# A change to a kernel

A Trainium2 kernel in raw Bass. Each change is traced through the code before it is run; then its result is given, and at the end why.

## The inputs

From the reference program:

~~~python
kernel_name = 'mk_seq_postln_d2_jaxref_r4_d88a14'
~~~

The reference program's inputs, by name, type and shape:

~~~text
L0_attn_x: float32 [4, 2048, 256]
L0_attn_Wq: float32 [256, 256]
L0_attn_bq: float32 [256]
L0_attn_Wk: float32 [256, 256]
L0_attn_bk: float32 [256]
L0_attn_Wv: float32 [256, 256]
L0_attn_bv: float32 [256]
L0_attn_Wo: float32 [256, 256]
L0_attn_bo: float32 [256]
L0_attn_orf: float32 [64, 16]
L0_ffn_w_gate: float32 [704, 256]
L0_ffn_w_up: float32 [704, 256]
L0_ffn_w_down: float32 [256, 704]
L1_attn_wq: float32 [256, 256]
L1_attn_wk_a: float32 [64, 256]
L1_attn_wk_b: float32 [256, 64]
L1_attn_wv_a: float32 [64, 256]
L1_attn_wv_b: float32 [256, 64]
L1_attn_wo: float32 [256, 256]
L1_ffn_w_router: float32 [256, 8]
L1_ffn_wi: float32 [8, 256, 1024]
L1_ffn_wo: float32 [8, 1024, 256]
~~~

## The kernel

This version passes the check below. Parts that the changes do not touch are left out, as marked.

~~~python
from collections import Counter
from contextlib import ExitStack
from itertools import chain
import numpy as np
import concourse.bass as bass
from concourse import mybir
F32 = mybir.dt.float32
BF16 = mybir.dt.bfloat16
I32 = mybir.dt.int32
U32 = mybir.dt.uint32
ALU = mybir.AluOpType
ACT = mybir.ActivationFunctionType
AX = mybir.AxisListType.X
P = 128
# ... lines 15 to 30 left out
def keys_order(b):
# ... lines 32 to 34 left out
    for C in range(4 * b, 4 * b + 4):
        ahead = made(C + 1) if C % 4 < 3 else []
        for j in range(4):
            n = 4 * C + j
            yield [("phi", n)] + [("kv", n - 2)] * (n % 16 > 1)
# ... lines 40 to 49 left out
        C = 4 * b + c
        for ht in range(2):
            yield [("q", C, ht)]
        yield [("fq", C), ("nq", C)]
        for ht in range(2):
# ... lines 55 to 67 left out
        for name, C in (u[:2] for u in units if u[0] in behind):
# ... lines 69 to 84 left out
def inputs_order(G):
    for step in (("qx", G), ("xa", G), ("xb", G, 0), ("xb", G, 1), ("xb", G, 2), ("xb", G, 3)):
# ... lines 87 to 371 left out
def program(nc, t, ctx):
    plan = make_plan()
    at, a_no, d_no = {}, {}, {}
    before = {s: {} for s in ("num", "o", "wt")}
# ... lines 376 to 378 left out
        at[step] = times[step[0]]
# ... lines 380 to 383 left out
    def sb(name, shape, dt=F32):
        return ctx.enter_context(nc.sbuf_tensor(name, shape, dt))
    def sem(name):
        return ctx.enter_context(nc.semaphore(name))
    def dram(name, shape, dt=F32):
        return nc.dram_tensor(name, shape, dt, kind="Internal").ap()
    ps = ctx.enter_context(nc.psum_tensor("ps", [P, 4096], F32))
    bank = lambda i, n=1: ps[:, 512 * i:512 * (i + n)]
# ... lines 392 to 401 left out
    def take(name, shape, dt=F32):
        n = int(np.prod(shape[1:]))
        words = n if dt in (F32, I32, U32) else (n + 1) // 2
        with ExitStack() as place:
            if top[0]:
                place.enter_context(nc.sbuf_tensor(f"below_{name}", [P, top[0]], F32))
            v = place.enter_context(nc.sbuf_tensor(name, shape, dt))
        top[0] += (words + 7) // 8 * 8
        assert top[0] <= WORDS, (name, top[0])
        return v[tuple(slice(None) for _ in shape)]
# ... lines 412 to 421 left out
    kT = [take(f"kT{i}", [P, 2, 512]) for i in range(2)]
# ... lines 423 to 426 left out
    Wblk = take("Wblk", [P, 512])
    n8 = take("n8", [P, 8])
# ... lines 429 to 434 left out
    k2 = [take(f"k2{i}", [P, 2, 512]) for i in range(2)]
    qT = [take(f"qT{i}", [P, 2, 512]) for i in range(2)]
    q2 = take("q2", [P, 2, 512])
    va = [take(f"va{i}", [P, 4, 16, 32]) for i in range(2)]
    ns = [take(f"ns{i}", [P, 4, 16]) for i in range(2)]
    phi = [take(f"phi{i}", [P, 1024]) for i in range(3)]
# ... lines 441 to 446 left out
    bf = phi[0].bitcast(BF16)
    vq = [v.rearrange("p a b c -> p (a b c)").rearrange("p (a b) -> p a b", a=4) for v in va]
    way = ({"q2": q2, "stk": stk, "m2": m2, "sr": sr, "rB": rB, "phq": phq, "banks": (4, 5, 7)},
           {"q2": k2[0], "stk": bf[:, 0:512], "m2": bf[:, 512:1024], "sr": phi[1][:, 0:512], "rB": phi[1][:, 512:1024],
# ... lines 451 to 552 left out
    h3 = [take(f"h3{i}", [P, 8, 160]) for i in range(2)]
    assert top[0] <= low_pb + 4096
    top[0] = stack_at + 4096
    xr.append(take("xr0", [P, 10, 256]))
    er = take("er", [P, 6, 256])
    assert top[0] <= mxr_at, (top[0], mxr_at)
    top[0] = low3
    xr.append(take("xr1", [P, 10, 256]))
    assert top[0] <= hi3 + 1024
    top[0] = hi3 + 1024
    ypar.append(take("ypar0", [P, 5, 256]))
    assert top[0] <= route_at
    top[0] = mxr_at
    yT = take("yT", [P, 2, 640])
    top[0] = 0
    ypar.append(take("ypar1", [P, 10, 256]))
    half = lambda buf, g, f: buf[g][:, 5 * f:5 * f + 5, :] if g else buf[0]
    wi, wo = [], []
    for e, o in enumerate((0, 8192, 24576, stack_at, 4096, 12288, 16384, 28672)):
        top[0] = o
        wi.append(take(f"wi_e{e}", [P, 2, 1024]))
        wo.append(take(f"wo_e{e}", [P, 8, 256]))
    eo = [dram(f"eo{g}", (SLOTS + 1, D)) for g in range(2)]
    x1d = dram("x1d", (8192, D))
    x2d = dram("x2d", (8192, D))
    qd = dram("qd", (4, 6, 256, 2048), BF16)
    kd = dram("kd", (4, 6, 256, 2048), BF16)
    vdr = dram("vdr", (4, 16, 4, P, P))
    rd = dram("rd", (4, 512))
    (pe_k, pe_v, pe_kn, pe_phi, pe_kv, pe_kvt, pe_q, pe_nq, pe_pq, pe_den, pe_num, pe_o, pe_wt, pe_tt, pe_up,
     pe_dn, pe_fold, pe_A, pe_D, pe_V, pe_xt, pe_eu, pe_ed) = (sem(n) for n in (
        "pe_k", "pe_v", "pe_kn", "pe_phi", "pe_kv", "pe_kvt", "pe_q", "pe_nq", "pe_pq", "pe_den", "pe_num", "pe_o",
        "pe_wt", "pe_tt", "pe_up", "pe_dn", "pe_fold", "pe_A", "pe_D", "pe_V", "pe_xt", "pe_eu", "pe_ed"))
    (act_k, act_kn, act_phi, act_kvs, act_q, act_nq, act_pq, act_wq, act_wt, act_xa, act_ha, act_tt, act_up, act_norm, act_fold, act_A,
     act_Ob, act_r2, act_xt, act_eu, act_ed, act_v, pe_bo) = (sem(n) for n in (
        "act_k", "act_kn", "act_phi", "act_kvs", "act_q", "act_nq", "act_pq", "act_wq", "act_wt", "act_xa", "act_ha", "act_tt", "act_up", "act_norm",
        "act_fold", "act_A", "act_Ob", "act_r2", "act_xt", "act_eu", "act_ed", "act_v", "pe_bo"))
    (dve_setup, dve_phi, dve_kvt, dve_nq, dve_rec, dve_at, dve_o, dve_bn, dve_ag, dve_norm,
     dve_wq, dve_qx, dve_qh, dve_rh, dve_up, dve_da, dve_D, dve_mx, dve_den, dve_vst, dve_tri,
     dve_route, dve_r1, dve_rM, dve_slots, dve_mix) = (sem(n) for n in (
        "dve_setup", "dve_phi", "dve_kvt", "dve_nq", "dve_rec", "dve_at", "dve_o",
        "dve_bn", "dve_ag", "dve_norm", "dve_wq", "dve_qx", "dve_qh", "dve_rh", "dve_up", "dve_da", "dve_D", "dve_mx",
        "dve_den", "dve_vst", "dve_tri", "dve_route", "dve_r1", "dve_rM", "dve_slots", "dve_mix"))
    (pool_setup, pool_res, pool_k2, pool_phi, pool_q, pool_pq, pool_eps, pool_eps1, pool_rstd, pool_shift, dve_wr, pool_qx,
     pool_ps, pool_R2, pool_at) = (sem(n) for n in (
        "pool_setup", "pool_res", "pool_k2", "pool_phi", "pool_q", "pool_pq", "pool_eps",
        "pool_eps1", "pool_rstd", "pool_shift", "dve_wr", "pool_qx", "pool_ps", "pool_R2", "pool_at"))
    (ld_ident, ld_k, ld_v, ld_n, ld_orf, ld_q, ld_o, ld_selq, ld_w, ld_l1, ld_l2, ld_xc, ld_eb, ld_route, ld_rows, ld_at, ld_pk, ld_den) = (
        sem(n) for n in ("ld_ident", "ld_k", "ld_v", "ld_n", "ld_orf", "ld_q", "ld_o", "ld_selq", "ld_w", "ld_l1",
                         "ld_l2", "ld_xc", "ld_eb", "ld_route", "ld_rows", "ld_at", "ld_pk", "ld_den"))
    st_clear, st_x1, st_x2, st_parts, st_rd = (sem(n) for n in ("st_clear", "st_x1", "st_x2", "st_parts", "st_rd"))
    ld_x = [sem(f"ld_x{i}") for i in range(8)]
    ld_xk, ld_xq, ld_qk, ld_gp = (
        [sem(f"{n}{i}") for i in range(2)]
        for n in ("ld_xk", "ld_xq", "ld_qk", "ld_gp"))
    ld_ones = [sem(f"ld_ones{i}") for i in range(2)]
    st_vst = [sem(f"st_vst{i}") for i in range(3)]
    ld_qm = [sem(f"ld_qm{i}") for i in range(4)]
    ld_we = [sem(f"ld_we{i}") for i in range(8)]
    ld_gx, st_of, st_fin, pool_of, dve_iv, pe_yt, act_yt = (
        sem(n) for n in ("ld_gx", "st_of", "st_fin", "pool_of", "dve_iv", "pe_yt", "act_yt"))
    st_er = [sem(f"st_er{i}") for i in range(6)]
    a_of = lambda *step: a_no[step]
    d_of = lambda *step: d_no[step]
    beside_ffn = lambda step: step[0] in ("pt", "pa", "px", "pp", "pv") and step[1] == 0
    a_bank = lambda step: bank(6 if beside_ffn(step) else (a_no[step] - 1) % 3)
    beside_experts = lambda step: d_no[step] > d_no["phase3",]
    d_banks = lambda step: bank(2 * (d_no[step] % 2), 2) if d_no[step] <= EARLY else bank((6 + d_no[step] % 2) if beside_experts(step) else 4 + 2 * ((d_no[step] - 1) % 2), 2 if step[0] == "M" else 1)
    stats_at, norm_at, mix_at = {}, {}, {}
    for step in plan:
        if step[0] in ("st0", "st1", "st2", "yp"):
            stats_at[step] = len(stats_at) + 1
        if step[0] in ("ap0", "ap2", "yn"):
            norm_at[step] = len(norm_at) + 1
        if step[0] in ("yw", "yp"):
            mix_at[step] = len(mix_at) + 1
    Q, QH = 5, 7
    def prepared(w, b):
        w.wait_ge(st_parts, 96 * 8 * (b + 1))
        for i in range(3):
# ... lines 633 to 638 stand in the diff
            return eng.matmul(out, a, b, start=start, stop=stop, skip_group_check=skip)
        def tr(out, a, n=P):
            return eng.transpose(out, a, ident[0:n, 0:n])
        def k(C, ht):
            i, o = C % 2, k_bank(C, ht)
            w.wait_ge(ld_k, 32)
            w.wait_ge(ld_xk[i], 16 * (C // 2 + 1))
            if C < 4:
                if ht and C:
                    w.wait_ge(act_kn, at["kn", C - 1])
                elif C:
                    w.wait_ge(act_k, at["k", C - 1, 0])
            elif ht:
                w.wait_ge(act_k, at["k", C, 0])
            elif C % 4:
                w.wait_ge(act_kn, at["kn", C - 1])
            else:
                w.wait_ge(dve_kvt, C // 4)
            mm(o, WT["k"][:, 0, ht * P:(ht + 1) * P], xk[i][:, 0, :], True, False)
            mm(o, WT["k"][:, 1, ht * P:(ht + 1) * P], xk[i][:, 1, :], False, True).then_inc(pe_k, 1)
        def v(C, g):
            i = C % 2
            w.wait_ge(ld_v, 16)
            if C < 4:
                if C:
                    w.wait_ge(act_v, at["v", C - 1, g])
            elif g:
                w.wait_ge(act_v, at["v", C, 0])
            else:
                w.wait_ge(act_k, at["k", C, 1])
            for j in (0, 1):
                for k in range(2):
                    d = mm(v_bank(C, g)[:, 256 * j:256 * j + 256], xk[i][:, k, (2 * g + j) * P:(2 * g + j + 1) * P], WT["v"][:, k, :], k == 0, k == 1)
            d.then_inc(pe_v, 1)
        def kn(C):
            w.wait_ge(pool_k2, at["k", C, 1])
            w.wait_ge(ld_n, 32)
            if C >= 4:
# ... lines 677 to 683 stand in the diff
            w.wait_ge(act_k, at["k", C, 1])
            w.wait_ge(dve_setup, 4)
# ... lines 686 to 692 stand in the diff
            w.wait_ge(pool_phi, n + 1)
            w.wait_ge(act_v, at["v", C, 1])
            first = n % 16 == 0
            if first and n:
                w.wait_ge(act_kvs, n // 16)
# ... lines 698 to 704 stand in the diff
            w.wait_ge(ld_o, 48)
            for k in range(2):
                d = mm(bank(7)[:, 0:256], bvo["v"][:, k * P:(k + 1) * P], WT["o"][:, k, :], k == 0, k == 1)
            d.then_inc(pe_bo, 1)
        def kvt(b):
            w.wait_ge(act_kvs, b + 1)
            w.wait_ge(ld_ident, 16)
            w.wait_ge(act_kn, at["kn", 4 * b + 3])
            tr(bank(0)[:, 0:P], kvS[:, 0:P])
            tr(bank(0)[:, P:2 * P], kvS[:, P:2 * P]).then_inc(pe_kvt, 1)
        def wt(m, a):
            w.wait_ge(dve_wr, 3 * (m + 1))
            w.wait_ge(ld_ident, 16)
            w.wait_ge(act_wt, at["wt", m, a] - 1)
            w.wait_ge(dve_rec, before["num"]["wt", m, a])
            w.wait_ge(dve_setup, 6)
            w.wait_ge(dve_o, before["o"]["wt", m, a])
            n = 64 if a == 5 else P
            for kt in range(2):
                if m == 2:
                    d = tr(bank(7)[0:n, kt * P:(kt + 1) * P], wxn[:, kt * 704 + a * P:kt * 704 + a * P + n])
                else:
                    d = tr(bank(7)[:, kt * P:kt * P + n], wxn[0:n, a * 256 + kt * P:a * 256 + (kt + 1) * P], n)
            d.then_inc(pe_wt, 1)
        def q(C, ht):
            i, b4 = C % 2, way_of(C)["banks"][0]
            w.wait_ge(ld_q, 32)
            w.wait_ge(ld_xq[i], 16 * (C // 2 + 1))
            if ht:
                w.wait_ge(act_q, at["q", C, 0])
            elif former(C) is not None:
                w.wait_ge(dve_o, at["o", former(C), 1])
            elif C:
                w.wait_ge(dve_kvt, 4)
            else:
                w.wait_ge(act_kn, 4)
            mm(bank(b4), WT["q"][:, 0, ht * P:(ht + 1) * P], xq_[i][:, 0, :], True, False)
            mm(bank(b4), WT["q"][:, 1, ht * P:(ht + 1) * P], xq_[i][:, 1, :], False, True).then_inc(pe_q, 1)
        def nq_(C):
            b4 = way_of(C)["banks"][0]
            w.wait_ge(pool_q, at["q", C, 1])
            w.wait_ge(ld_n, 32)
            w.wait_ge(act_q, at["q", C, 1])
            mm(bank(b4)[0:96, :], nq[:, 0, :], way_of(C)["q2"][:, 0, :], True, False)
            mm(bank(b4)[0:96, :], nq[:, 1, :], way_of(C)["q2"][:, 1, :], False, True).then_inc(pe_nq, 1)
        def pq(C, ht, g):
            i, (b4, b5, b7) = C % 2, way_of(C)["banks"]
            w.wait_ge(act_q, at["q", C, 1])
            w.wait_ge(dve_setup, 4)
            if C == 0:
                w.wait_ge(act_v, at["v", 3, 1])
            if ht or g:
                w.wait_ge(act_pq, at["pq", C, (2 * ht + g - 1) // 2, (g + 1) % 2])
            elif former(C) is not None:
                w.wait_ge(act_pq, at["pq", former(C), 1, 1])
# ... lines 760 to 767 stand in the diff
                d = mm(bank(b5 + k), selq[0:96, 4 * ht + 2 * g + k, :], way_of(C)["stk"][0:96, :], False, True)
            d.then_inc(pe_pq, 1)
        def num(C, ht):
            b4, b5, b7 = way_of(C)["banks"]
            phq = way_of(C)["phq"]
            V, Dn = kvV[C // 4 % 2], kvD[C // 4 % 2]
            w.wait_ge(pool_pq, at["pq", C, ht, 1])
            w.wait_ge(dve_kvt, C // 4 + 1)
            if ht:
                w.wait_ge(dve_rec, at["num", C, 0])
            elif former(C) is not None:
                w.wait_ge(dve_o, at["o", former(C), 0])
            else:
                w.wait_ge(act_kvs, 4 if C else 0)
            if b7 == 7:
                w.wait_ge(act_wt, before["wt"]["num", C, ht])
                w.wait_ge(dve_setup, 6)
            for k in range(4):
                d = mm(bank(b7)[32 * k:32 * k + 32, :], Dn[:, 4 * ht + k, :], phq[ht][:, k, :])
            d.then_inc(pe_den, 1)
            if ht:
                w.wait_ge(dve_at, 2 * at["num", C, 0])
            else:
                w.wait_ge(dve_nq, 3 * at["nq", C])
            for k in range(4):
                d = mm(bank(b4)[32 * k:32 * k + 32, :], V[:, 4 * ht + k, :], phq[ht][:, k, :])
            d.then_inc(pe_num, 1)
        def o(C, g):
            b4, b5, b7 = way_of(C)["banks"]
            bb = (b7, b4)[g]
            w.wait_ge(dve_at, 2 * at["num", C, 1] - 1 + g)
            w.wait_ge(ld_o, 48)
            if bb == 7:
                w.wait_ge(act_wt, before["wt"]["o", C, g])
            for j in range(2):
                for k in range(2):
                    T = 2 * g + j
                    d = mm(bank(bb)[:, 256 * j:256 * j + 256], aT[C % 2][:, k, T * P:(T + 1) * P], WT["o"][:, k, :], k == 0, k == 1)
            d.then_inc(pe_o, 1)
        def phase1():
            w.wait_ge(dve_o, 32)
            w.wait_ge(act_wt, 18)
        def fold(i):
            w.wait_ge(ld_l1, 64)
            if i == 0:
                for k in range(2):
                    for o in range(2):
                        d = mm(bank(6)[:, 256 * k + P * o:256 * k + P * o + P], wq1[:, o, k * P:(k + 1) * P], rot[:, o, :])
            elif i == 1:
                w.wait_ge(act_fold, 1)
                for o in range(2):
                    d = mm(bank(6)[0:64, P * o:P * o + P], wkb[:, o, :], rot[:, o, :])
            elif i == 2:
                w.wait_ge(ld_l2, 64)
                w.wait_ge(dve_vst, 4)
                w.wait_ge(act_fold, 2)
                for k in range(2):
                    d = mm(bank(6)[:, 0:8], lat[:, 0:P], wr8[:, k, :], k == 0, k == 1)
            else:
                w.wait_ge(dve_vst, 5)
                for o in range(2):
                    for k in range(2):
                        d = mm(bank(6)[:, 8 * o:8 * o + 8], wo1d[:, k, o * P:(o + 1) * P], wrc[:, k, :], k == 0, k == 1)
            d.then_inc(pe_fold, 1)
        def tt(T):
            s, p = at["tt", T], (T - 4) // 2
            w.wait_ge(act_tt, 2 * (s - 1))
            if T + 1 < NT:
                w.wait_ge(pool_qx, 4 * ((T + 1) // 4 + 1))
            if T >= 4:
                w.wait_ge(dve_rh, p + 1)
            for g in range(2):
                if T + 1 < NT:
                    d = tr(bank(4 + g)[:, 384:512], xq[(T + 1) // 4 % 2][:, (T + 1) % 4 * 256 + g * P:(T + 1) % 4 * 256 + (g + 1) * P])
                if T >= 4:
                    for k in range(3):
                        kk = 3 * g + k
                        n = 64 if kk == 5 else P
                        o = 704 * (T % 2) + kk * P
                        d = tr(bank(4 + g)[0:n, k * P:(k + 1) * P], hn[p % 2][:, o:o + n])
                d.then_inc(pe_tt, 1)
        def up(T):
# ... lines 850 to 854 left out
            for k in range(2):
                for n in range(2):
                    d = mm(bank(n)[:, 0:352], xqT[b][:, k, :], wgT[:, k, n * 352:(n + 1) * 352], k == 0, k == 1)
# ... lines 858 to 860 left out
            for k in range(2):
                for n in range(2):
                    d = mm(bank(2 + n)[:, 0:352], xqT[b][:, k, :], wuT[:, k, n * 352:(n + 1) * 352], k == 0, k == 1)
            d.then_inc(pe_up, 1)
        def dn(T):
# ... lines 866 to 869 left out
            for k in range(6):
                n = 64 if k == 5 else P
                d = mm(bank(7)[:, 0:256], hT[b][0:n, k, :], wdT[0:n, k, :], k == 0, k == 5)
# ... lines 873 to 897 left out
        def pa(b, c):
# ... lines 899 to 901 left out
            mm(o, wkaT[:, 0, :], x2T[:, 0, :], True, False)
            mm(o, wkaT[:, 1, :], x2T[:, 1, :], False, True).then_inc(pe_A, 1)
        def px(b, c):
# ... lines 905 to 907 left out
            for j in range(4):
                for k in range(2):
                    d = mm(o[:, 8 * j:8 * j + 8], x2T[:, k, j * P:(j + 1) * P], wrc[:, k, :], k == 0, k == 1)
            d.then_inc(pe_A, 1)
        def pp(b, c, qk, ht):
            w.wait_ge(act_fold, 2)
            o = for_act("pp", b, c, qk, ht)
            if qk == "q":
                mm(o, wqR[:, 0, ht * P:(ht + 1) * P], x2T[:, 0, :], True, False)
                d = mm(o, wqR[:, 1, ht * P:(ht + 1) * P], x2T[:, 1, :], False, True)
            else:
                w.wait_ge(act_A, a_of("pa", b, c))
                d = mm(o, wkR[0:64, ht * P:(ht + 1) * P], lat[0:64, :])
            d.then_inc(pe_A, 1)
        def pv(b, c, j):
            w.wait_ge(act_A, a_of("pa", b, c))
            o = for_act("pv", b, c, j)
            mm(o[:, 0:256], lat[64:128, j * P:(j + 1) * P], wvb[64:128, :]).then_inc(pe_A, 1)
        def M_(n, qc, i, q, h):
# ... lines 927 to 932 left out
            for k in range(2):
                r = slice(64 * k, 64 * k + 64)
                d = mm(o[:, 512 * k:512 * k + 512], QM[r, i, qt * P:(qt + 1) * P], KM[r, i, (2 * h + k) * 512:(2 * h + k + 1) * 512])
# ... lines 936 to 940 left out
        def S(n, st, i):
# ... lines 942 to 946 left out
            mm(o, KS[0:98, s, kt * P:(kt + 1) * P], QS[0:98, s, qc * 512:(qc + 1) * 512]).then_inc(pe_A, 1)
        def V(n, st):
# ... lines 949 to 953 left out
            for i in range(4):
                d = mm(bank(3)[32 * i:32 * i + 32, :], VA[n % 2][:, kt, 32 * i:32 * i + 32], Pb[(4 * x - 4 + i) % 9], kt == 0, kt == 15)
            d.then_inc(pe_V, 1)
        def fo(T):
# ... lines 958 to 961 left out
            for k in range(2):
                d = mm(o[:, 0:264], aTb[b % 2][:, k, T % 16 * P:(T % 16 + 1) * P], wo1[:, k, :], k == 0, k == 1)
            d.then_inc(pe_D, 1)
        def r6(g):
# ... lines 966 to 968 left out
            mm(o, trib[:, P:2 * P], M.rearrange("p a b c -> p (a b c)")).then_inc(pe_D, 1)
        def r8(g):
            o = for_dve("r8", g)
            mm(o, trib[:, 0:P], M.rearrange("p a b c -> p (a b c)")).then_inc(pe_D, 1)
# ... lines 973 to 976 left out
        def im(g, j):
            w.wait_ge(dve_iv, at["iv", g, j])
            o = for_dve("im", g, j)
            for i in range(8):
                d = mm(o[:, 0:50], oh[j % 2][:, i, :], mvt[j % 2][:, i, :, :].rearrange("p a b -> p (a b)"), i == 0, i == 7)
# ... lines 982 to 989 left out
        def eu(g, e, n):
# ... lines 991 to 997 left out
            for m, f in enumerate(fs):
                for k in range(2):
                    d = mm(o[:, 160 * m:160 * m + 160], wi[e][:, k, f * P:(f + 1) * P], xT[:, k, c:c + 160], k == 0, k == 1)
            d.then_inc(pe_eu, 1)
        def ed(g, e):
# ... lines 1003 to 1005 left out
            for k in range(2):
                for f in range(8):
                    d = mm(bank(4)[:, 160 * k:160 * k + 160], wo[e][:, f, k * P:(k + 1) * P], h3[e % 2][:, f, :], f == 0, f == 7)
# ... lines 1009 to 1017 left out
        stages = {"k": k, "v": v, "kn": kn, "phi": phi_, "kv": kv, "bo": bo, "kvt": kvt, "wt": wt, "q": q, "nq": nq_, "pq": pq, "num": num,
# ... lines 1019 to 1024 left out
    def scalar_program(eng):
# ... lines 1026 to 1028 left out
        def k(C, ht):
# ... lines 1030 to 1033 left out
            eng.activation(kT[C % 2][:, ht, :], k_bank(C, ht), ACT.Identity, bias=bqk["k"][:, ht:ht + 1], scale=1.0).then_inc(act_k, 1)
        def v(C, g):
# ... lines 1036 to 1039 left out
            copy(va[C % 2][:, 2 * g:2 * g + 2, :, 0:16].rearrange("p j h d -> p (j h) d"),
                 v_bank(C, g).rearrange("p (a b) -> p a b", b=16)).then_inc(act_v, 1)
        def kn(C):
# ... lines 1043 to 1045 left out
            copy(flat(ns[C % 2]), k_bank(C, 1)[:, 0:64]).then_inc(act_kn, 1)
        def phi_(n):
            w.wait_ge(dve_phi, n + 1)
            eng.activation(phi[n % 3], phi[n % 3], ACT.Exp, bias=0.0, scale=1.0).then_inc(act_phi, 1)
# ... lines 1050 to 1059 left out
        def xa(G):
            w.wait_ge(dve_qx, Q * (G + 1))
            w.wait_ge(pool_qx, 4 * G)
            magnitude(xc, xq[G % 2]).then_inc(act_xa, 1)
# ... lines 1064 to 1074 left out
        def q(C, ht):
# ... lines 1076 to 1080 left out
            eng.activation(qT[C % 2][:, ht, :], bank(b4), ACT.Identity, bias=bqk["q"][:, ht:ht + 1], scale=1.0).then_inc(act_q, 1)
# ... lines 1082 to 1089 left out
        def pq(C, ht, g):
            b5 = way_of(C)["banks"][1]
# ... lines 1092 to 1098 left out
            eng.activation(flat(way_of(C)["phq"][ht][:, 2 * g:2 * g + 2, :]), bank(b5, 2), ACT.Exp, bias=0.0, scale=1.0).then_inc(act_pq, 1)
# ... lines 1100 to 1217 left out
        stages = {"k": k, "v": v, "kn": kn, "phi": phi_, "kvs": kvs, "wa": wa, "xa": xa, "ha": ha, "wt": wt, "q": q, "nq": nq_, "pq": pq,
# ... lines 1219 to 1224 left out
    def vector_program(eng):
# ... lines 1226 to 1238 left out
        def norm_stats(x, step, tiles=4):
# ... lines 1240 to 1248 left out
        def norm_apply(x, of, tiles=4):
# ... lines 1250 to 1254 left out
        def setup():
            eng.memset(Wblk, 0.0).then_inc(dve_setup, 1)
            for v in va:
                eng.memset(v, 1.0).then_inc(dve_setup, 1)
            w.wait_ge(ld_orf, 128)
            eng.tensor_scalar(Wblk, Wblk, 0.5, None, ALU.mult).then_inc(dve_setup, 1)
# ... lines 1261 to 1278 left out
        def phi_(n):
# ... lines 1280 to 1284 left out
            eng.tensor_tensor(phi[n % 3].rearrange("p (a b) -> p a b", a=16), bank(1, 2).rearrange("p (a b) -> p a b", a=16),
# ... lines 1286 to 1309 left out
        def num(C, ht):
            f, (b4, b5, b7) = way_of(C), way_of(C)["banks"]
# ... lines 1312 to 1319 left out
            for i in range(2):
                c = slice(256 * i, 256 * i + 256)
# ... lines 1322 to 1343 left out
        def qx(G):
            i = G % 2
            w.wait_ge(dve_norm, norm_at["ap0", G])
            if G < 2:
# ... lines 1348 to 1350 left out
            else:
                w.wait_ge(pe_tt, 2 * at["tt", 4 * G - 6])
                w.wait_ge(pool_qx, 4 * (G - 1))
                w.wait_ge(dve_qx, Q * (G - 1))
            quant(X[:, 4 * G:4 * G + 4, :].rearrange("p a b -> p (a b)"), 1024, xs[i][0], xs[i][1], xq[i], dve_qx, Q * G)
# ... lines 1356 to 1507 left out
        def iv(g, j):
# ... lines 1509 to 1511 left out
            ks = slice(8 * j, 8 * j + 8)
# ... lines 1513 to 1552 left out
        stages = {"setup": setup, "wq": wq, "wb": wb, "bo": bo, "phi": phi_, "kvt": kvt, "nq": nq_, "num": num, "o": o, "st0": st0,
# ... lines 1554 to 1560 left out
    def pool_program(eng):
# ... lines 1562 to 1573 left out
        def k(C, ht):
            w.wait_ge(act_k, at["k", C, ht])
            w.wait_ge(pe_kn, C - 1 if C > 1 else 0)
            x = kT[C % 2][:, ht, :]
            eng.tensor_tensor(k2[C % 2][:, ht, :], x, x, ALU.mult).then_inc(pool_k2, 1)
        def phi_(n):
            w.wait_ge(act_phi, n + 1)
            eng.tensor_scalar(phi[n % 3], phi[n % 3], 1e-6, 0.125, ALU.add, ALU.mult).then_inc(pool_phi, 1)
        def q(C, ht):
# ... lines 1583 to 1587 left out
            x = qT[C % 2][:, ht, :]
# ... lines 1589 to 1635 left out
        def xb(G, i):
            x = xq[G % 2]
            w.wait_ge(act_xa, G + 1)
            w.wait_ge(pool_qx, 4 * G + i)
# ... lines 1640 to 1645 left out
            else:
                v = x.rearrange("p (b k) -> p b k", k=16)
                d = eng.tensor_tensor(v, v, xs[G % 2][0].unsqueeze(2).to_broadcast([P, 64, 16]), ALU.mult)
# ... lines 1649 to 1703 left out
        stages = {"setup": setup, "res": res, "k": k, "phi": phi_, "q": q, "pq": pq, "st0": st0, "st1": st1, "st2": st2,
# ... lines 1705 to 1709 left out
    def sync_program(eng):
# ... lines 1711 to 1715 left out
        def setup():
# ... lines 1717 to 1721 left out
            for h in range(8):
                load(Wblk[16 * h:16 * h + 16, 64 * h:64 * h + 64], t["orfT"]).then_inc(ld_orf, 16)
            load(n8, t["n8"]).then_inc(ld_n, 16)
# ... lines 1725 to 1906 left out
def layout(inputs):
# ... lines 1908 to 1930 left out
    n8, nq, sq = np.zeros((P, 8), np.float32), np.zeros((P, 2, 96), np.float32), np.zeros((96, 8, 2, 64), np.float32)
    for h in range(8):
        n8[16 * h:16 * h + 16, h] = -0.125
# ... lines 1934 to 1937 left out
    a["n8"], a["nq"], a["selq"] = n8, nq.reshape(P, 192), sq.reshape(96, 1024)
# ... lines 1939 to 1979 left out
~~~

## The check

Each version is built for the chip and then run in the instruction-level simulator with its race detector on. The run must end, and the outputs must be finite and agree with the reference within bounds. A version can fail by a data race, a semaphore race, a deadlock, NaN or inf, wrong values, a read of memory that it has not written, or a refusal by the build. The simulator fills memory that was never written with NaN and refuses most reads of bytes that still belong to an earlier tile.

## Change 1, to the kernel above

~~~diff
--- before.py
+++ after.py
@@ -633,6 +633,8 @@
             w.wait_ge(st_vst[i], 16 * ((16 * b + 18 - i) // 3))
     k_bank = lambda C, ht: bank(4 if C < 4 and ht else 0)
     v_bank = lambda C, g: bank(5 + g if C < 4 else 0)
+    place = lambda h: 8 * (h // 4 % 2) + 4 * (h // 8) + h % 4
+    by_place = lambda v: v.rearrange("p (r t q) -> p t r q", r=2, t=2)
     def tensor_program(eng):
         w = Once(eng)
         def mm(out, a, b, start=True, stop=True, skip=False):
@@ -677,7 +679,7 @@
                 w.wait_ge(act_v, at["v", C, 1])
             for j in range(4):
                 for ht in range(2):
-                    d = mm(k_bank(C, 1)[:, 16 * j + 8 * ht:16 * j + 8 * ht + 8], k2[C % 2][:, ht, j * P:(j + 1) * P], n8)
+                    d = mm(by_place(k_bank(C, 1)[:, 16 * j:16 * j + 16])[:, ht, :, :], k2[C % 2][:, ht, j * P:(j + 1) * P], n8)
             d.then_inc(pe_kn, 1)
         def phi_(n):
             C, j = divmod(n, 4)
@@ -686,7 +688,9 @@
             if n:
                 w.wait_ge(dve_phi, n)
             for ht in range(2):
-                d = mm(bank(1 + ht), kT[C % 2][:, ht, j * P:(j + 1) * P], Wblk)
+                for r in range(2):
+                    s = slice(64 * r, 64 * r + 64)
+                    d = mm(bank(1 + r)[:, 256 * ht:256 * ht + 256], kT[C % 2][s, ht, j * P:(j + 1) * P], Wblk[s, 256 * r:256 * r + 256])
             d.then_inc(pe_phi, 1)
         def kv(n):
             C, j = divmod(n, 4)
@@ -698,7 +702,7 @@
             for G in range(4):
                 for k in range(4):
                     h = 8 * (G // 2) + 2 * k + G % 2
-                    d = mm(bank(3)[32 * k:32 * k + 32, 64 * G:64 * G + 64], va[C % 2][:, j, h, :], phi[n % 3][:, 64 * h:64 * h + 64],
+                    d = mm(bank(3)[32 * k:32 * k + 32, 64 * G:64 * G + 64], va[C % 2][:, j, h, :], phi[n % 3][:, 64 * place(h):64 * place(h) + 64],
                            first and G == 0, False, True)
             d.then_inc(pe_kv, 1)
         def bo():
@@ -760,8 +764,8 @@
             else:
                 w.wait_ge(dve_phi, 64 if C else 0)
             for k in range(2):
-                p = 2 * g + k
-                mm(bank(b5 + k), Wblk[:, P * p:P * p + P], qT[i][:, ht, :], True, False)
+                s, c = slice(32 * (2 * g + k), 32 * (2 * g + k) + 32), slice(P * (2 * g + k), P * (2 * g + k) + P)
+                mm(bank(b5 + k), Wblk[s, c], qT[i][s, ht, :], True, False)
             w.wait_ge(dve_nq, 3 * at["nq", C])
             w.wait_ge(pool_setup, 6)
             for k in range(2):
~~~

### Trace

1. The hunks in order:
   - Two lambdas are added, `place` (head to slot) and `by_place` (a view of 16 columns).
   - `kn`: the output columns of bank 0 or 4 go through `by_place`.
   - `phi_`: two matmuls with K=128, N=512 into banks 1 and 2 become four with K=64, N=256.
   - `kv`: the moving slice of `phi[n % 3]` uses `place(h)`.
   - `pq`: the first matmul of each pair takes 32 rows of `Wblk` and `qT` in place of 128.

   No semaphore, wait or buffer size changes.

2. Names. `take` has `with ExitStack() as place`, which binds a local of `take`; the new `place` in `program` is a separate binding, and `take` never reads it. In `pq` the old `p` is gone: the following line uses `4 * ht + 2 * g + k`, not `p`. The new `s` and `c` are local and differ from `C`. In `phi_`, `s` and `r` are local too.

3. `phi_` values. `Wblk` is zeroed and loaded by `load(Wblk[16 * h:16 * h + 16, 64 * h:64 * h + 64], t["orfT"])`, so it is block diagonal. For r=0, rows 0 to 63 hold heads 0 to 3 and columns 0 to 255; for r=1, rows 64 to 127 hold heads 4 to 7 and columns 256 to 511. `Wblk[s, 256 * r:256 * r + 256]` is exactly the nonzero quarter.
   - ht=0, r=0: bank 1 columns 0:256, heads 0 to 3, slots 0 to 3.
   - ht=0, r=1: bank 2 columns 0:256, heads 4 to 7, slots 8 to 11.
   - ht=1, r=0: bank 1 columns 256:512, heads 8 to 11, slots 4 to 7.
   - ht=1, r=1: bank 2 columns 256:512, heads 12 to 15, slots 12 to 15.

   All 1024 columns are written. `place(5)` = 8·1+0+1 = 9, `place(9)` = 0+4+1 = 5, `place(15)` = 8+4+3 = 15: each agrees.

4. Does the second `start=True` in bank 1 destroy the first half? The Trainium skill's PSUM page states that `first_mm` clears bits, not data, and that the rest of the bank stays readable. Neither half accumulates further, so both survive.

5. Do the two row tiles collide? The PSUM page warns that different row tiles must not write one bank at the same time. Here r=0 writes only bank 1 and r=1 only bank 2, for both values of ht. The indexing by `1 + r` rather than `1 + ht` keeps them apart; with `1 + ht` they would have met. The increment sits on the fourth matmul, and the TensorE page has matmuls start and complete in program order, so `pe_phi` covers all four. The next tile's overwrite is still held by `w.wait_ge(dve_phi, n)`.

6. `kn` order. The vector stage views banks 1 and 2 as 16 slots of 64, so its per-head term from `ns` must be in slot order. `by_place` splits 16 columns as r=2, t=2, q=4; `[:, ht, :, :]` gives [128, 2, 4], strides 8 and 1, offset 4·ht. Column 4r+q of `n8` is head 8·ht+4r+q and lands at 8r+4ht+q.
   - ht=0: columns 0–3 and 8–11.
   - ht=1: columns 4–7 and 12–15.

   The two cover all 16 for each j, so the copy of `k_bank(C, 1)[:, 0:64]` to `ns` reads no unwritten column. The order equals `place`. The second operand of the vector `phi_` is left out; the printed head of that instruction keeps `a=16`, which fits a slot-wise `ns`.

7. Is the three-dimensional output legal against the moving operand `n8` of shape [P, 8]? Element counts are both 8, the partition dimension is 0 alone, and the stride is inside one bank. The PSUM page describes strided matmul outputs as setting bits only on the addressed columns, so the hardware accepts them; non-contiguity costs speed only. Each of the eight matmuls has start and stop true, with disjoint columns, so nothing accumulates. Whether the builder compares shapes rather than counts is not shown; this is a residual risk.

8. `kv`. `va[C % 2][:, j, h, :]` stays in head order, since `v` is untouched; the moving operand now is `phi[...][:, 64 * place(h):...]`. For G=1, k=2: h=5, slot 9, columns 576:640, which is head 5 by step 3. For G=3, k=3: h=15, slot 15, columns 960:1024. `place` is a permutation of 16, so no access leaves the 1024 columns. The output position in bank 3 is unchanged, so `kvt` and all later parts see the old layout. The exponential and the scaling are elementwise over the whole tile and do not care about order.

9. `pq` values. The old stationary operand `Wblk[:, P * p:P * p + P]` covers heads 2p and 2p+1, whose nonzero rows are 32p to 32p+31. The new slice is rows 32(2g+k) and columns 128(2g+k): p=0 takes rows 0:32, columns 0:128; p=3 takes rows 96:128, columns 384:512. The dropped rows multiplied zeros. `qT[i][s, ht, :]` has the same partitions as the stationary operand. `selq` and the nq side keep head order, as does this output, so the accumulated pair matches.

10. Legality of the K=32 tiles. The TensorE page lists row starts 0, 32, 64 and 96 with matching operand starts; p=3 at 96 is among them. The output has 128 partitions from 0, so the column tile starts at 0.

11. Row-tile collision in `pq`: the 32-row matmul opens bank b5+k, and `selq[0:96, ...]` then adds to the same bank. For p=0, 1, 2 the 32 rows lie inside rows 0:96, so both use a common row group and run one after the other. For p=3 (g=1, k=1) rows 96:128 are disjoint from 0:96. Could they write bank b5+1 at once? Between them stands `selq` with k=0 into bank b5, which has its own 512 columns on rows 0:96. The k=1 `selq` needs those same rows, so it starts after that stream, while the p=3 matmul, issued earlier and also 512 columns, must by program-order completion finish before the k=0 one. No overlap results. The two 32-row matmuls themselves use banks b5 and b5+1.

12. Accumulation in `pq`: the first matmul has start true and writes 128 partitions × 512 columns, setting every bit; the second adds everywhere. Two groups are open at once but in two banks, which is legal. The waits `dve_nq` and `pool_setup` remain between them.

13. Weighing. The permutation is carried consistently through `phi_`, `kn` and `kv`, and the q side stays in head order with only zero rows dropped. The riskiest new access is the set of row-tiled writes to shared banks; `bank(1 + r)` closes it in `phi_` and the intervening k=0 `selq` matmul closes it in `pq`. What remains is a possible builder objection to the [128, 2, 4] output or a row start of 96. A pass is forecast.

Verdict before the run: it passes the check (chance of passing: 80 in 100).

### Result

The version passed the check. It also gave the right result on a Trainium2 chip.

## Why change 1 passed

A near version failed with a data race:

~~~text
PsumBankConflict: PSUM bank conflict (core 0): PE WRITE(ps) and the earlier PE WRITE(ps) both use PSUM bank 1, partitions 0-31, and nothing orders them: the earlier instruction is PE instruction #21 and engine PE is only synchronized with PE instructions through #4. PSUM collision: two Tensor Engine matmuls from different row tiles (stationary operands at SBUF partitions 0 and 64, tiling mode 64x128) write the same PSUM bank quadrant (partitions 0-127 and 0-127) without ordering. The PE array runs different row tiles of one tiling mode concurrently; on trn2 this is NRT error 1004 (PSUM_COLLISION) at 4 or more fp32 columns per matmul and silently wrong sums at 1-2 columns.
[cut]
~~~

From that version to this one:

~~~diff
--- before.py
+++ after.py
@@ -634,4 +634,6 @@
     k_bank = lambda C, ht: bank(4 if C < 4 and ht else 0)
     v_bank = lambda C, g: bank(5 + g if C < 4 else 0)
+    place = lambda h: 8 * (h // 4 % 2) + 4 * (h // 8) + h % 4
+    by_place = lambda v: v.rearrange("p (r t q) -> p t r q", r=2, t=2)
     def tensor_program(eng):
         w = Once(eng)
@@ -678,5 +680,5 @@
             for j in range(4):
                 for ht in range(2):
-                    d = mm(k_bank(C, 1)[:, 16 * j + 8 * ht:16 * j + 8 * ht + 8], k2[C % 2][:, ht, j * P:(j + 1) * P], n8)
+                    d = mm(by_place(k_bank(C, 1)[:, 16 * j:16 * j + 16])[:, ht, :, :], k2[C % 2][:, ht, j * P:(j + 1) * P], n8)
             d.then_inc(pe_kn, 1)
         def phi_(n):
@@ -686,7 +688,8 @@
             if n:
                 w.wait_ge(dve_phi, n)
-            for ht, r in ((0, 0), (1, 1), (0, 1), (1, 0)):
-                s, c = slice(64 * r, 64 * r + 64), slice(256 * r, 256 * r + 256)
-                d = mm(bank(1 + ht)[:, c], kT[C % 2][s, ht, j * P:(j + 1) * P], Wblk[s, c])
+            for ht in range(2):
+                for r in range(2):
+                    s = slice(64 * r, 64 * r + 64)
+                    d = mm(bank(1 + r)[:, 256 * ht:256 * ht + 256], kT[C % 2][s, ht, j * P:(j + 1) * P], Wblk[s, 256 * r:256 * r + 256])
             d.then_inc(pe_phi, 1)
         def kv(n):
@@ -700,5 +703,5 @@
                 for k in range(4):
                     h = 8 * (G // 2) + 2 * k + G % 2
-                    d = mm(bank(3)[32 * k:32 * k + 32, 64 * G:64 * G + 64], va[C % 2][:, j, h, :], phi[n % 3][:, 64 * h:64 * h + 64],
+                    d = mm(bank(3)[32 * k:32 * k + 32, 64 * G:64 * G + 64], va[C % 2][:, j, h, :], phi[n % 3][:, 64 * place(h):64 * place(h) + 64],
                            first and G == 0, False, True)
             d.then_inc(pe_kv, 1)
~~~

The easiest break was `phi_`. Its matmuls now use 64-row halves, two row tiles of the array. The message states that different row tiles of one tiling mode run concurrently and must not write one PSUM bank quadrant unordered; the PSUM page of the Trainium skill agrees.

Here `bank(1 + r)` ties bank to row tile: bank 1 is written only from rows 0-63, bank 2 only from rows 64-127, for both values of `ht`.

The near version wrote `bank(1 + ht)[:, c]` in the order `((0, 0), (1, 1), (0, 1), (1, 0))`. So rows 0-63 and then rows 64-127 wrote bank 1. The message names bank 1 and stationary operands at partitions 0 and 64; the pair is likely the first and third matmul. Disjoint columns did not excuse it, nor did the bank 2 matmul issued between them.

In `pq` a 32-row matmul and the 96-row `selq` matmul share a bank. They pass likely because they are not of one tiling mode; the mode of `selq` is not printed. The 32-row tiles of one call use banks `b5` and `b5 + 1`, and within one `C` each later call waits on `act_pq` for the call before it.

The version passed the check and gave the right result on a Trainium2 chip.

The trace in hindsight. The forecast was right. Step 5 decided it: "The indexing by `1 + r` rather than `1 + ht` keeps them apart".

Step 11 is right that the k=0 `selq` matmul stands between, but its "No overlap results", drawn from program order, rests on an argument that the check does not accept. The near version also had a matmul in another bank, sharing rows with the later one, between its two bank 1 writes, and was reported. The check takes no order from such a matmul; likely the differing tiling modes keep `pq` legal. Step 13 repeats it: "the intervening k=0 `selq` matmul closes it".

The TensorE page's program-order completion is thus not accepted by the check as ordering between two row tiles of one tiling mode that write one bank.

The result settles the doubts over the [128, 2, 4] output and row start 96. Step 6 rested partly on left-out vector lines.

To carry over. When a matmul is cut into smaller row tiles, check that no two different row tiles of one tiling mode write the same PSUM bank quadrant without a wait or an explicit drain between them. Disjoint columns, or a matmul to another bank issued between them, do not order them.
